# Expert feed-forward, causal linear attention and second expert feed-forward

A Trainium2 kernel in raw Bass, and a series of changes to it. Each change is traced through the code, then its result is given.

The kernel routes tokens through a gated expert feed-forward, runs causal linear attention, then a second expert feed-forward, for 8 sequences of 1024 tokens with 512 features. SP, PE, ACT, DVE and Pool each run their own instruction queue, and only semaphores order the queues; `Engine.wait_ge` leaves out a wait whose count that queue has already met. The attention loop handles 64 tiles of 128 tokens over steps `n` from -2 to 71, with different stages of neighbouring tiles in the same step. PE accumulates in the eight banks of `ps`; bank 3 holds the attention output, which is split into a rounded part `ATH` and a remainder `ATL` for the output projection into bank 0. Bank 1 is shared by the query transposes, the gate transposes and logits of the second feed-forward, and its merge steps.

## The inputs

The reference program's inputs, by name, type and shape:

~~~text
L0_attn_x: float32 [8, 1024, 512]
L0_attn_Wq: float32 [512, 512]
L0_attn_bq: float32 [512]
L0_attn_Wk: float32 [512, 512]
L0_attn_bk: float32 [512]
L0_attn_Wv: float32 [512, 512]
L0_attn_bv: float32 [512]
L0_attn_Wo: float32 [512, 512]
L0_attn_bo: float32 [512]
L0_ffn_gate_w: float32 [32, 512]
L0_ffn_gate_b: float32 [32]
L0_ffn_w1: float32 [32, 513, 2048]
L0_ffn_w2: float32 [32, 2049, 512]
~~~

## The kernel

This version passes the check below. Parts that the changes do not touch are left out, as marked.

~~~python
import concourse.bass as bass
from concourse import mybir
from contextlib import ExitStack
class Engine:
    def __init__(self, eng):
        self.eng, self.met = eng, {}
    def wait_ge(self, sem, value):
        if value > self.met.get(id(sem), 0):
            self.eng.wait_ge(sem, value)
            self.met[id(sem)] = value
    def dma_start(self, out, in_):
        return self.eng.dma_start(out, in_)
def macaron_block(nc, x, Wq, bq, Wk, bk, Wv, bv, Wo, bo, gate_w, gate_b, w1, w2, out):
    F = mybir.dt.float32
    R = mybir.dt.float32r
    ALU = mybir.AluOpType
    ACT = mybir.ActivationFunctionType
    AX = mybir.AxisListType
    B, S, D, E, H = 8, 1024, 512, 32, 2048
    NT = B * S // 128
    LOWEST = -3.4028234663852886e38
    EPS = 1e-5
    xtd = nc.dram_tensor("xt_scratch", (B * S // 512, 128, 4, 512), F).ap()
    pd = nc.dram_tensor("p_scratch", (NT, 128, 3, D), F).ap()
    XW = D + E
    xmd = nc.dram_tensor("x2_weight_scratch", (B * S, XW), F).ap()
# ... lines 27 to 31 left out
    with ctx:
        SIZE = 57040
        CUT = 38272
        big = ctx.enter_context(nc.sbuf_tensor("big", [128, CUT], F))
        big2 = ctx.enter_context(nc.sbuf_tensor("big2", [128, SIZE - CUT], F))
        base = nc.sbuf_base - 4 * SIZE
        ps = ctx.enter_context(nc.psum_tensor("ps", [128, 8, 512], F))
        def sem(name):
            return ctx.enter_context(nc.semaphore(name))
        class Area:
            def __init__(self, at):
                self.at = at
            def take(self, n):
                self.at += n
                assert self.at <= CUT or self.at - n >= CUT
                return big[:, self.at - n:self.at] if self.at <= CUT else big2[:, self.at - n - CUT:self.at - CUT]
        SLOT = 4096
# ... lines 49 to 52 left out
        M = [a.take(2048).rearrange("p (h t) -> p h t", h=2) for _ in range(2)]
        MG = a.take(1120).rearrange("p (k c) -> p k c", k=4)
        SEL = a.take(288)
        assert a.at == CUT
        O = a.take(1024).rearrange("p (g n) -> p g n", g=2)
        b_at = a.at
        B1, B2 = a.take(512), a.take(512)
        IDN, TRI = a.take(128), a.take(128)
        tri_at = a.at
        a.take(256)
        GT = a.take(128).rearrange("p (k e) -> p k e", k=4)
        BK, BO = a.take(512), a.take(512)
        sm_at = a.at
        SM = a.take(384)
        wo_at = a.at
        WO = a.take(2048).rearrange("p (k n) -> p k n", k=4)
        os_at = a.at
        OS = [a.take(512) for _ in range(8)]
        hid_at = a.at
        HG = [a.take(512) for _ in range(2)]
        PT = [a.take(512) for _ in range(2)]
        ht_at = a.at
        HT = [a.take(512) for _ in range(4)]
# ... lines 76 to 79 left out
        MT = a.take(256).rearrange("p (c e) -> p c e", c=8)
        assert a.at <= SIZE
        def at(p, n):
            t = Area(p)
            return t.take(n)
        ring = [at(SLOT * i, SLOT) for i in range(8)]
        def halves(name, p, n):
            return nc.alloc_sbuf_tensor_at(name, [128, n], R, offset=base + 4 * p)[:, :]
        WTH = [halves(f"wth{m}", w_at + 2048 * m, 2048).rearrange("p (k n) -> p k n", k=4) for m in range(3)]
        WTL = [halves(f"wtl{m}", w_at + 6144 + 2048 * m, 2048).rearrange("p (k n) -> p k n", k=4) for m in range(3)]
        XTH = [halves(f"xth{i}", xs_at + 512 * i, 512).rearrange("p (k t) -> p k t", k=4) for i in range(2)]
        XTL = [halves(f"xtl{i}", xs_at + 1024 + 512 * i, 512).rearrange("p (k t) -> p k t", k=4) for i in range(2)]
        OCH = [halves(f"och{i}", oc_at + 512 * i, 512).rearrange("p (k t) -> p k t", k=4) for i in range(2)]
        OCL = [halves(f"ocl{i}", oc_at + 1024 + 512 * i, 512).rearrange("p (k t) -> p k t", k=4) for i in range(2)]
        WOH, WOL = (halves(f"wo{i}", xg_at + 2048 * i, 2048).rearrange("p (k n) -> p k n", k=4) for i in range(2))
        KH, KL, ATH, ATL = (halves(f"s{i}", wo_at + 512 * i, 512) for i in range(4))
        UPTO, AFTER = (halves(f"tri{i}", tri_at + 128 * i, 128) for i in range(2))
        XG = [at(xg_at + 2048 * i, 2048).rearrange("p (k t) -> p k t", k=4) for i in range(2)]
        pst_at = os_at + 1024
        PST = [at(pst_at + 1536 * i, 1536).rearrange("p (u n) -> p u n", u=3) for i in range(2)]
        WST = [at(p, 2048).rearrange("p (k n) -> p k n", k=4) for p in (oc_at, pst_at)]
        OC = HG
        OW = [at(hid_at + 1024 + 512 * i, 512) for i in range(6)]
        s = Area(0)
        MS = [s.take(1024) for _ in range(2)]
        X1 = [s.take(512) for _ in range(4)]
        PB = [s.take(1536).rearrange("p (u n) -> p u n", u=3) for _ in range(2)]
        X2, AT = s.take(512), s.take(512)
        PB += [s.take(1536).rearrange("p (u n) -> p u n", u=3) for _ in range(2)]
        QT, KT = s.take(512), s.take(512)
        ST = s.take(2048).rearrange("p (r n) -> p r n", r=4)
        XT3A = [s.take(512).rearrange("p (k t) -> p k t", k=4) for _ in range(2)]
        L = [at(xs_at, 1024), s.take(1024)]
        assert s.at == 4 * SLOT
        n3 = Area(hid_at)
        NX = 13
        XN3 = [n3.take(512) for _ in range(NX)]
        KV = [n3.take(128) for _ in range(2)]
# ... lines 118 to 120 left out
        PR = B1
        g1 = Area(oc_at)
        GW = g1.take(512)[0:32, :]
        PR3 = [g1.take(512), B2]
        BQ = g1.take(512)
        XT4 = [at(p, 2048).rearrange("p (k t) -> p k t", k=4) for p in (wo_at, hid_at, ht_at)]
        XLA = [at(p, 2048).rearrange("p (t d) -> p t d", t=4) for p in (*range(w_at, m_at, 2048), os_at, os_at + 2048)]
        NX4 = len(XLA)
        TILES = [[XLA[n // 4][:, n % 4, :] for n in range(4 * NX4)], XN3]
        XS = [at(wo_at + XW * i, XW) for i in range(11)] + [at(xs_at + XW * i, XW) for i in range(5)]
        PICK, RANK = M[0][:, 0, :], M[0][:, 1, :]
        WT = [BK[:, 32 * i:32 * i + 32] for i in range(16)]
        ST6 = [SM[:, 8 * i:8 * i + 6] for i in range(4)]
        MV = [SM[:, 32 + 4 * i:34 + 4 * i] for i in range(4)]
        VE = [SM[:, 48 + i:49 + i] for i in range(4)]
        RS = [SM[:, 52 + i:53 + i] for i in range(4)]
        NHALF = SM[:, 56:57]
        GB = SM[:, 57:58]
        HALF = SM[:, 58:59]
        T8 = SM[:, 64:72]
        NMX = SM[:, 72:73]
        SUM = SM[:, 73:74]
        NM = [SM[:, 76 + i:77 + i] for i in range(2)]
        RSUM = SM[:, 74:75]
        DEN = SM[:, 80:96]
        RDEN = SM[:, 96:112]
        MVG = [SM[:, 112 + 8 * i:120 + 8 * i].rearrange("p (t m) -> p t m", m=2) for i in range(2)]
        VEG, RSG, NMG = ([SM[:, p + 4 * i:p + 4 + 4 * i] for i in range(2)] for p in (128, 136, 144))
        STD = SM[:, 160:224]
        BVT = SM[:, 224:228]
# ... lines 151 to 153 left out
        NONE = SM[:, 240:248]
        EARLIER = SM[:, 256:384]
        IDX = nc.alloc_sbuf_tensor_at("idx", [128, 16], mybir.dt.uint32, offset=base + 4 * (sm_at + 160))[:, :]
        SX1 = [SM[:, 6 + 8 * i:7 + 8 * i] for i in range(2)]
        SQ1 = [SM[:, 22 + 8 * i:23 + 8 * i] for i in range(2)]
        NG = NT // 4
        def sem(name):
            return ctx.enter_context(nc.semaphore(name))
        def sems(name, n):
            return [sem(f"{name}{i}") for i in range(n)]
# ... lines 164 to 177 left out
                             "s_pr3", "s_mend", "s_mg"))
        s_used, s_hg, s_htT, s_ht, s_pt, s_sel, s_o = (sem(n) for n in (
            "s_used", "s_hg", "s_htT", "s_ht", "s_pt", "s_sel", "s_o"))
        s_wT, s_wth, s_wtl, s_bo, s_bo2, s_xsh, s_xsl, s_pu, s_pea, s_ped = (sem(n) for n in (
            "s_wT", "s_wth", "s_wtl", "s_bo", "s_bo2", "s_xsh", "s_xsl", "s_pu", "s_pea", "s_ped"))
        s_oc, s_ocT, s_och, s_ocl, s_ow, s_os = (sem(n) for n in (
            "s_oc", "s_ocT", "s_och", "s_ocl", "s_ow", "s_os"))
        s_c, s_x1, s_tk, s_tqv, s_x1sq, s_x1ve, s_x1rs, s_x1b = (sem(n) for n in (
            "s_c", "s_x1", "s_tk", "s_tqv", "s_x1sq", "s_x1ve", "s_x1rs", "s_x1b"))
        s_eb, s_qb, s_qe, s_ke, s_v, s_ktT, s_kt, s_qtT, s_qt, s_S, s_st, s_av, s_at = (sem(n) for n in (
            "s_eb", "s_qb", "s_qe", "s_ke", "s_v", "s_ktT", "s_kt", "s_qtT", "s_qt", "s_S", "s_st", "s_av", "s_at"))
        s_kh, s_kl, s_after, s_ath, s_atl, s_woh, s_wol = (sem(n) for n in (
            "s_kh", "s_kl", "s_after", "s_ath", "s_atl", "s_woh", "s_wol"))
        s_upto, s_pr, s_red, s_rcp, s_qn, s_kv, s_kva, s_nm = (sem(n) for n in (
            "s_upto", "s_pr", "s_red", "s_rcp", "s_qn", "s_kv", "s_kva", "s_nm"))
        s_op, s_x2, s_x2sq, s_x2ve, s_x2rs, s_x2n, s_g3T, s_xt3, s_lg3, s_L3, s_fin, s_fout = (
            sem(n) for n in ("s_op", "s_x2", "s_x2sq", "s_x2ve", "s_x2rs", "s_x2n", "s_g3T", "s_xt3", "s_lg3",
                             "s_L3", "s_fin", "s_fout"))
        def slot_of(g):
            return g % 4 if g < 4 * E else (4, 5, 6, 7, 2, 0, 1, 3)[g % 8]
# ... lines 198 to 203 left out
        def xt4_on_dve(n):
            g, j = n // 4, n % 4
            return j == 3 or (j == 1 and g % 2 == 0)
        on_dve = [sum(xt4_on_dve(m) for m in range(n)) for n in range(NT + 1)]
        def kvs(n):
            return 7 * (n // 8) + min(n % 8, 7)
        def groups(k):
            return max(0, min((k - 1) // 4, NT // 4))
        def steps(k, first):
            return 8 + max(0, min((k - first) // 8 + 1, B))
        def quad(b):
            return slice(32 * (b % 4), 32 * (b % 4) + 32)
        def h4(t):
            return t.rearrange("p (g n) -> p g n", g=4)
        def batch(g, after):
            b = (g - after) // 2
            return [b] if (g - after) % 2 == 0 and 0 <= b < B else []
        def load_done(g):
            return d_xg[g % NX4], 16 * (g // NX4 + 1)
        def mm(o, l, r, start, stop):
            return nc.tensor.matmul(o, l, r, start=start, stop=stop, skip_group_check=True)
        def transpose4(k, src):
            for j in range(4):
                t = nc.tensor.transpose(ps[:, k, 128 * j:128 * j + 128], src[:, 128 * j:128 * j + 128], IDN[:, :])
            return t
        def tt(o, p, q, op):
            return nc.vector.tensor_tensor(o, p, q, op)
        def consts_pool(pool):
            n = 0
            for o, v in ((IDN, 0.0), (TRI, 1.0), (HALF, 0.5), (NHALF, -0.5), (MG[:, :, 256:280], 0.0)):
                pool.wait_ge(s_cst, n)
                nc.gpsimd.memset(o, v).then_inc(s_cst, 1)
                n += 1
            def select(t, pattern, cm, base, op, fill):
                nc.gpsimd.affine_select(out=t, in_=t, compare_op=op, fill=fill, base=base, pattern=pattern,
                                        channel_multiplier=cm).then_inc(s_cst, 1)
# ... lines 240 to 243 left out
        def select_pool(pool):
            pool.wait_ge(s_ht0, 4)
            nc.gpsimd.memset(SEL, 0.0).then_inc(s_selc, 1)
            for q in range(4):
                for v in range(4):
# ... lines 249 to 252 left out
        def hidden_pool(pool, p):
# ... lines 254 to 259 left out
            for v in range(4):
                pool.wait_ge(s_ht0, 4 * p + v)
                nc.gpsimd.memset(HT[v], 0.0).then_inc(s_ht0, 1)
        def keybias_pool(pool):
            pool.wait_ge(d_bias, 16 * 11)
            pool.wait_ge(s_rs4, NG)
            nc.gpsimd.tensor_tensor(BK, BK, BQ, ALU.add).then_inc(s_bk, 1)
        def consts_act(act):
            act.wait_ge(s_cst, 7)
            nc.scalar.copy(UPTO, TRI).then_inc(s_tri, 1)
            nc.scalar.activation(AFTER, TRI, ACT.Identity, scale=-1.0, bias=1.0).then_inc(s_tri, 1)
        def topk_max(dve, e):
            R_ = quad(e % 8)
            if e < 8:
                dve.wait_ge(s_L4, 2 * e + 2)
            else:
                dve.wait_ge(s_L3, 8 * (e - 8) + 8)
            nc.vector.max(T8[R_, :], L[e // 8][R_, :]).then_inc(s_top, 1)
        def topk_replace(dve, e):
            R_, b, m = quad(e % 8), e % 8, e // 8
            dve.wait_ge(s_top, 4 * e + 1)
            nc.vector.match_replace(M[m][R_, b // 4, :], T8[R_, :], L[e // 8][R_, :], LOWEST).then_inc(s_top, 1)
            nc.vector.tensor_scalar(NMX[R_, :], T8[R_, 0:1], -1.0, None, ALU.mult).then_inc(s_top, 1)
        def topk_mask(dve, e):
            R_, b, m = quad(e % 8), e % 8, e // 8
            W = M[m][R_, b // 4, :]
            dve.wait_ge(s_top, 4 * e + 2)
            tt(W, L[e // 8][R_, :], W, ALU.not_equal).then_inc(s_top, 1)
        def topk_exp(act, e):
            R_ = quad(e % 8)
            act.wait_ge(s_top, 4 * e + 4)
            nc.scalar.activation(L[e // 8][R_, :], L[e // 8][R_, :], ACT.Exp, bias=NMX[R_, :], accum_out=SUM[R_, :]).then_inc(s_exp, 1)
        def topk_weights(dve, e):
            R_, b, m = quad(e % 8), e % 8, e // 8
            W = M[m][R_, b // 4, :]
            dve.wait_ge(s_exp, e + 1)
            nc.vector.reciprocal(RSUM[R_, :], SUM[R_, :]).then_inc(s_rsum, 1)
            dve.wait_ge(s_rsum, e + 1)
            nc.vector.scalar_tensor_tensor(out=W, in0=L[e // 8][R_, :], scalar=RSUM[R_, :], in1=W, op0=ALU.mult,
                                           op1=ALU.mult).then_inc(s_wt, 1)
        def merge_transpose_pe(pe, e, k):
            b, m = e % 8, e // 8
            q = 32 * (b % 4)
            pe.wait_ge(s_wt, e + 1)
            for c in range(8):
                t = nc.tensor.transpose(ps[:, k, 32 * c:32 * c + 32],
                                        M[m][q:q + 32, b // 4, 128 * c:128 * c + 128], IDN[q:q + 32, q:q + 32])
            t.then_inc(s_mtr, 1)
        def merge_transpose_act(act, e, k):
            act.wait_ge(s_mtr, e + 1)
            act.wait_ge(s_mtok, e)
            if e > 8:
                act.wait_ge(d_mt, 16 * (e - 8))
            nc.scalar.copy(MT, ps[:, k, 0:256].rearrange("p (c e) -> p c e", c=8)).then_inc(s_mt, 1)
        def merge_tokens_pe(pe, e, k):
            b, m = e % 8, e // 8
# ... lines 316 to 321 left out
        def merge_tokens_act(act, e, k):
            act.wait_ge(s_mtok, e + 1)
            act.wait_ge(s_mend, e)
            nc.scalar.copy(PR3[e // 8], ps[:, k, :]).then_inc(s_pr3, 1)
        def merge_end_pe(pe, e, k):
            pe.wait_ge(s_pr3, e + 1)
            for j in range(4):
                t = nc.tensor.transpose(ps[:, k, 128 * j:128 * j + 128],
                                        PR3[e // 8].rearrange("p (c k) -> p k c", k=4)[:, j, :], IDN[:, :])
            t.then_inc(s_mend, 1)
        def merge_end_dve(dve, e, k):
            dve.wait_ge(s_mend, e + 1)
            if e >= 8:
                dve.wait_ge(s_used, 4 * E - 2)
            nc.vector.tensor_reduce(
                MG[:, :, 0:256].rearrange("p k (e b) -> p k e b", b=8)[:, :, :, e % 8],
                ps[:, k, :].rearrange("p (k q e) -> p k e q", k=4, q=4), AX.X, ALU.add).then_inc(s_mg, 1)
# ... lines 339 to 342 left out
            def load_x(g):
                sp.dma_start(XLA[g % NX4], xs[4 * g:4 * g + 4].rearrange("t p d -> p t d")).then_inc(d_xg[g % NX4], 16)
# ... lines 345 to 396 left out
        def gate_act(act):
            act.wait_ge(s_gwT, 1)
            nc.scalar.copy(GT, ps[:, 0, 0:128].rearrange("p (k e) -> p k e", k=4)).then_inc(s_gt, 1)
            for g in range(-2, NG + 5):
                for j in range(4):
# ... lines 402 to 487 left out
        def load_b1(sp):
            for j in range(4):
                sp.dma_start(B1[32 * j:32 * j + 32, :], w1[:, 512, 512 * j:512 * j + 512]).then_inc(d_b1, 16)
        def load_b2(sp):
            for j in range(4):
                sp.dma_start(B2[32 * j:32 * j + 32, :], w2[:, 2048, :]).then_inc(d_b2, 16)
        def load_biases(sp):
            load_b1(sp)
            load_b2(sp)
            for t_, s_ in ((BQ, bq), (BK, bk), (BO, bo)):
                sp.dma_start(t_, s_.partition_broadcast(128)).then_inc(d_bias, 16)
            for g in range(4):
                sp.dma_start(BVT[:, g:g + 1], bv[128 * g:128 * g + 128].rearrange("(p a) -> p a", a=1)).then_inc(d_bias, 16)
        def load_weight(sp, m):
            if m < 2:
                sp.wait_ge(s_mg, 8)
                sp.wait_ge(s_bk, 1)
            else:
                sp.wait_ge(s_wT, 4 * m - 4)
            sp.dma_start(WST[m % 2], (Wq, Wk, Wv, Wo)[m].rearrange("(o p) i -> p o i", p=128)).then_inc(d_wst[m % 2], 16)
        def load_xg(sp, h):
            sp.wait_ge(s_mtok, 4)
            sp.wait_ge(s_xsl, 4 * h - 4)
            sp.wait_ge(d_xts[h % 3], 16 * (h // 3 + 1))
            sp.dma_start(XG[h % 2], xtd[h]).then_inc(d_xgl[h % 2], 16)
        def store_mt(sp, b):
            sp.wait_ge(s_mt, 8 + b + 1)
            sp.dma_start(xmd[S * b:S * b + S, D:XW].rearrange("(c p) e -> p c e", p=128), MT).then_inc(d_mt, 16)
# ... lines 516 to 582 left out
        def scatter_pe(pe, p, G):
            pe.wait_ge(s_selc, 17)
            pe.wait_ge(s_pt, 8 * p + G + 1)
            for half in range(2):
                off = 128 * half + 28 - 4 * G
                t = mm(ps[:, 6 + half, :], SEL[:, off:off + 128], PT[G % 2], G == 0, G == 7)
            t.then_inc(s_sel, 1)
# ... lines 590 to 654 left out
        def weights_act(act):
            act.wait_ge(d_xts[0], 16 * 6)
            for u in range(16):
                m, kt = u // 4, u % 4
                act.wait_ge(s_wT, u + 1)
                nc.scalar.copy(WTH[m][:, kt, :] if m < 3 else WO[:, kt, :], ps[:, 2 + u % 2, :]).then_inc(s_wth, 1)
        def weights_dve(dve):
            for u in range(12):
                m, kt = u // 4, u % 4
                dve.wait_ge(s_wth, u + 1)
                tt(WTL[m][:, kt, :], ps[:, 2 + u % 2, :], WTH[m][:, kt, :].bitcast(F), ALU.subtract).then_inc(s_wtl, 1)
            dve.wait_ge(s_bo, 1)
            tt(BO, ps[:, 2, :], BO, ALU.add).then_inc(s_bo2, 1)
        def split_act(act, t):
            h = t // 4
            act.wait_ge(d_xgl[h % 2], 16 * (h // 2 + 1))
            act.wait_ge(s_pu, 3 * t - 3)
            nc.scalar.copy(XTH[t % 2], XG[h % 2][:, :, 128 * (t % 4):128 * (t % 4) + 128]).then_inc(s_xsh, 1)
        def split_dve(dve, t):
            h = t // 4
            dve.wait_ge(s_xsh, t + 1)
            dve.wait_ge(s_pu, 3 * t - 3)
            tt(XTL[t % 2], XG[h % 2][:, :, 128 * (t % 4):128 * (t % 4) + 128], XTH[t % 2].bitcast(F),
               ALU.subtract).then_inc(s_xsl, 1)
        def ahead_pe(pe, t):
            if t == 0:
# ... lines 681 to 695 left out
        def store_act(act, t):
            act.wait_ge(s_pea, 2 * t + 2)
            act.wait_ge(s_ped, t + 1)
            act.dma_start(pd[t], PST[t % 2]).then_inc(d_pst[t % 2], 16)
# ... lines 700 to 718 left out
        def center_dve(dve):
# ... lines 720 to 725 left out
            for h in range(2):
                dve.wait_ge(s_oc, h + 3)
                nc.vector.tensor_scalar(OC[h], O[:, h, :], MV[h][:, 0:1], 0.5, ALU.subtract, ALU.mult).then_inc(s_oc, 1)
            ahead_dve(dve, NT - 1)
            for h in range(2):
                dve.wait_ge(s_och, h + 1)
                tt(OCL[h], ps[:, 4 + h, :].rearrange("p (k t) -> p k t", k=4), OCH[h].bitcast(F),
                   ALU.subtract).then_inc(s_ocl, 1)
        def center_pe(pe):
            for h in range(2):
                pe.wait_ge(s_oc, h + 5)
                pe.wait_ge(s_pt, 8)
                transpose4(4 + h, OC[h]).then_inc(s_ocT, 1)
        def center_act(act):
            for h in range(2):
                act.wait_ge(s_ocT, h + 1)
                nc.scalar.copy(OCH[h], ps[:, 4 + h, :].rearrange("p (k t) -> p k t", k=4)).then_inc(s_och, 1)
        def outer_pe(pe, v):
            h, u = v // 3, v % 3
# ... lines 745 to 751 left out
        def outer_act(act, v):
            act.wait_ge(s_ow, v + 1)
            nc.scalar.copy(OW[v], ps[:, v % 2, :]).then_inc(s_os, 1)
        def outer_sp(sp, h):
            sp.wait_ge(s_o, 2)
# ... lines 757 to 764 left out
        def attention_sp(sp):
            def load_x1(n):
                sp.dma_start(X1[n % 4], xs[n]).then_inc(d_x1[n % 4], 16)
            def load_p(n):
                sp.wait_ge(d_pst[n % 2], 16 * (n // 2 + 1))
                sp.dma_start(PB[n % 4], pd[n]).then_inc(d_pb[n % 4], 16)
            def load_m(b):
                for u in range(4):
                    sp.dma_start(MS[b % 2][32 * u:32 * u + 32, :], M[0][quad(b), b // 4, :]).then_inc(d_ms[b % 2], 16)
# ... lines 774 to 787 left out
            for n in range(-2, NT + 2):
# ... lines 789 to 797 left out
                if 0 <= n and n + 4 < NT:
                    sp.wait_ge(s_av, n + 1)
                    load_p(n + 4)
                m = n + 2
# ... lines 802 to 808 left out
                if n == NT:
                    sp.wait_ge(s_pr, NT)
                    load_b1(sp)
            sp.wait_ge(s_av, NT)
            sp.wait_ge(s_op, NT)
            load_chunk(sp, 4 * E + 3)
# ... lines 815 to 828 left out
        def attention_pe(pe):
            def bank1(k):
                pe.wait_ge(s_L3, 4 * groups(k))
                pe.wait_ge(s_mt, steps(k, 12))
                pe.wait_ge(s_pr3, steps(k, 14))
                pe.wait_ge(s_mg, steps(k, 15))
# ... lines 835 to 839 left out
            for n in range(-2, NT + 8):
                live = 0 <= n < NT
                c, i = n % 8, n % 4
                if live:
                    pe.wait_ge(s_kt, n + 1)
                    pe.wait_ge(s_qt, n + 1)
                    pe.wait_ge(s_st, n)
                    for s_ in (s_x1sq, s_tk, s_tqv):
                        pe.wait_ge(s_, min(n + 2, NT))
                    for g in range(4):
                        for r in range(4):
                            R_ = slice(32 * r, 32 * r + 32)
                            t = mm(ps[:, 4 + r, 128 * g:128 * g + 128], h4(KT)[R_, g, :], h4(QT)[R_, g, :], True, True)
                            if g == 3:
                                t.then_inc(s_S, 1)
                if 0 <= n - 2 < NT:
                    pe.wait_ge(s_x2n, n - 1)
                    pe.wait_ge(s_qt, min(n + 1, NT))
                    pe.wait_ge(s_xt3, n - 2)
                    bank1(n - 1)
                    transpose4(1, XN3[(n - 2) % NX]).then_inc(s_g3T, 1)
                if 0 <= n - 1 < NT:
                    pe.wait_ge(s_atl, n)
                    for g in range(4):
                        t = mm(ps[:, 0, :], h4(ATL)[:, g, :], WOH[:, g, :], False, g == 3)
                    t.then_inc(s_op, 1)
                if live and c < 7:
                    pe.wait_ge(s_v, n + 1)
                    pe.wait_ge(s_at, n)
                    for g in range(4):
                        for r in range(4):
                            at_ = 128 * g + 32 * r
                            t = mm(ps[32 * r:32 * r + 32, 3, 32 * g:32 * g + 32], PB[i][:, 1, at_:at_ + 32],
                                   PB[i][:, 2, at_:at_ + 32], True, True)
                    t.then_inc(s_kv, 1)
                if 0 <= n + 1 < NT:
                    pe.wait_ge(s_pr, n + 1)
                    pe.wait_ge(s_kh, n + 2)
                    mm(ps[:, 2, :], UPTO, KH, (n + 1) % 8 == 0, False)
                if n >= 5 and n % 4 == 1 and n - 2 < NT:
                    pe.wait_ge(s_xt3, n - 1)
                    for k in range(4):
                        for j in range(4):
                            t = mm(ps[32 * j:32 * j + 32, 1, 0:128], GT[:, k, :], XT3[j][:, k, :], k == 0, k == 3)
                    t.then_inc(s_lg3, 1)
                if n >= 12 and c in (4, 6, 7):
                    pe.wait_ge(s_xt3, min(n - 1, NT))
                    bank1(n - 1)
                if n >= 12 and c == 4:
                    merge_transpose_pe(pe, 8 + (n - 12) // 8, 1)
                if n >= 14 and c == 6:
                    merge_tokens_pe(pe, 8 + (n - 14) // 8, 1)
                if n >= 15 and c == 7:
                    merge_end_pe(pe, 8 + (n - 15) // 8, 1)
                if 0 <= n + 1 < NT:
                    pe.wait_ge(s_kl, n + 2)
                    mm(ps[:, 2, :], UPTO, KL, False, False).then_inc(s_upto, 1)
                if live:
                    pe.wait_ge(s_at, n)
                    pe.wait_ge(s_kva, kvs(n + 1))
                    if c:
                        for g in range(4):
                            for r in range(4):
                                R_ = slice(32 * r, 32 * r + 32)
                                mm(ps[R_, 3, 128 * g:128 * g + 128], KV[c % 2][R_, 32 * g:32 * g + 32],
                                   h4(QT)[R_, g, :], g == 0, False)
                    pe.wait_ge(s_v, n + 1)
                    pe.wait_ge(s_st, n + 1)
                    for g in range(4):
                        for r in range(4):
                            o = ps[32 * r:32 * r + 32, 3, 128 * g:128 * g + 128]
                            t = mm(o, PB[i][:, 2, 128 * g + 32 * r:128 * g + 32 * r + 32],
                                   h4(ST[:, r, :])[:, g, :], c == 0, True)
                    t.then_inc(s_av, 1)
                m = n + 2
                if m < NT:
                    if live:
                        pe.wait_ge(s_st, n + 1)
                    for s_ in (s_x1sq, s_tk, s_tqv):
                        pe.wait_ge(s_, n + 2)
# ... lines 920 to 929 left out
                if 0 <= m < NT:
                    if m == 0:
                        pe.wait_ge(s_os, 6)
                    pe.wait_ge(s_ke, m + 1)
                    pe.wait_ge(s_x2sq, m - 1)
                    transpose4(0, PB[m % 4][:, 1, :]).then_inc(s_ktT, 1)
                    if m % 8 < 7:
                        pe.wait_ge(s_pr, m + 1)
                        mm(ps[:, 2, :], AFTER, KH, False, False)
                        mm(ps[:, 2, :], AFTER, KL, False, False).then_inc(s_after, 1)
                    pe.wait_ge(s_qn, m + 1)
                    pe.wait_ge(s_xt3, n - 1)
                    bank1(n)
                    transpose4(1, PB[m % 4][:, 0, :]).then_inc(s_qtT, 1)
                if live:
                    pe.wait_ge(s_kt, min(n + 2, NT))
                    pe.wait_ge(s_x2sq, n)
                    pe.wait_ge(s_ath, n + 1)
                    for g in range(4):
                        mm(ps[:, 0, :], h4(ATH)[:, g, :], WOH[:, g, :], g == 0, False)
                        mm(ps[:, 0, :], h4(ATH)[:, g, :], WOL[:, g, :], False, False)
        def attention_act(act):
            center_act(act)
            act.wait_ge(s_xsl, NT)
            nc.scalar.copy(WOH, WO).then_inc(s_woh, 1)
            for v in range(6):
                outer_act(act, v)
            act.wait_ge(s_bk, 1)
            nc.scalar.activation(BK, BK, ACT.Exp).then_inc(s_eb, 1)
            for n in range(-2, NT + 8):
                live = 0 <= n < NT
# ... lines 961 to 967 left out
                if live:
                    act.wait_ge(s_qtT, n + 1)
                    act.wait_ge(s_av, n)
                    nc.scalar.copy(QT, ps[:, 1, :]).then_inc(s_qt, 1)
                if 0 <= n - 2 < NT:
                    t = n - 2
                    act.wait_ge(s_nm, t + 1)
                    if t >= NX:
                        act.wait_ge(s_mtok, 8 + (t - NX) // 8 + 1)
                    nc.scalar.activation(XN3[t % NX], X2, ACT.Identity, bias=NM[t % 2],
                                         scale=RS[2 + t % 2]).then_inc(s_x2n, 1)
                if nxt:
                    act.wait_ge(s_tqv, m + 1)
                    act.wait_ge(s_x1rs, m + 1)
                    nc.scalar.activation(PB[m % 4][:, 0, :], PB[m % 4][:, 0, :], ACT.Exp,
                                         scale=RS[m % 2]).then_inc(s_qe, 1)
                    act.wait_ge(s_tk, m + 1)
                    nc.scalar.activation(PB[m % 4][:, 1, :], PB[m % 4][:, 1, :], ACT.Exp,
                                         scale=RS[m % 2]).then_inc(s_ke, 1)
                    act.wait_ge(s_ke, m + 1)
                    act.wait_ge(s_wol, 1)
                    act.wait_ge(s_upto, m)
                    act.wait_ge(s_after, kvs(m))
                    nc.scalar.copy(KH, PB[m % 4][:, 1, :]).then_inc(s_kh, 1)
                if n >= 11 and c == 3:
                    topk_exp(act, 8 + (n - 11) // 8)
                if 0 <= n - 2 < NT:
                    act.wait_ge(s_g3T, n - 1)
                    act.wait_ge(s_lg3, (n - 2) // 4)
                    nc.scalar.copy(XT3[(n - 2) % 4], ps[:, 1, :].rearrange("p (k t) -> p k t", k=4)).then_inc(s_xt3, 1)
                if nxt:
                    nc.scalar.activation(PB[m % 4][:, 2, :], PB[m % 4][:, 2, :], ACT.Identity,
                                         scale=RS[m % 2]).then_inc(s_v, 1)
                if n >= 12 and c == 4:
                    merge_transpose_act(act, 8 + (n - 12) // 8, 1)
                if 0 <= n - 1 < NT:
                    t = n - 1
                    act.wait_ge(s_x2, t + 1)
                    act.wait_ge(s_x2ve, t - 1)
                    nc.scalar.activation(ps[:, 0, :], X2, ACT.Square, bias=SX2[t % 2], scale=-float(D),
                                         accum_out=SQ2[t % 2]).then_inc(s_x2sq, 1)
                if n >= 14 and c == 6:
                    merge_tokens_act(act, 8 + (n - 14) // 8, 1)
                if n >= 5 and n % 4 == 1 and n - 2 < NT:
                    t = n - 2
                    q = 32 * (t // 8 % 4)
                    act.wait_ge(s_lg3, t // 4 + 1)
                    act.wait_ge(s_wt, 8 + t // 8 - 3)
                    for j in range(4):
                        at_ = 128 * ((t - 3 + j) % 8)
                        nc.scalar.activation(L[1][q:q + 32, at_:at_ + 128], ps[32 * j:32 * j + 32, 1, 0:128],
                                             ACT.Identity, bias=GB[32 * j:32 * j + 32, :]).then_inc(s_L3, 1)
                if live:
                    act.wait_ge(s_av, n + 1)
                    act.wait_ge(s_atl, n)
                    nc.scalar.copy(AT, ps[:, 3, :]).then_inc(s_at, 1)
                    act.wait_ge(s_at, n + 1)
                    act.wait_ge(s_op, n)
                    nc.scalar.copy(ATH, AT).then_inc(s_ath, 1)
                if nxt:
                    act.wait_ge(s_ktT, m + 1)
                    act.wait_ge(s_S, 4 * m)
                    nc.scalar.copy(KT, ps[:, 0, :]).then_inc(s_kt, 1)
        def attention_dve(dve):
            center_dve(dve)
            dve.wait_ge(s_woh, 1)
            tt(WOL, WO, WOH.bitcast(F), ALU.subtract).then_inc(s_wol, 1)
            SCORES = ps[:, 4:8, :].rearrange("p r (g t) -> p (r g) t", g=4)
            MASKED = ST.rearrange("p r (g t) -> p (r g) t", g=4)
            for n in range(-2, NT + 8):
                live = 0 <= n < NT
                c = n % 8
                if live:
                    dve.wait_ge(s_S, 4 * n + 4)
                    dve.wait_ge(s_av, n)
                    tt(MASKED, SCORES, TRI.unsqueeze(1).broadcast_to([128, 16, 128]), ALU.mult).then_inc(s_st, 1)
                if live and c < 7:
                    dve.wait_ge(s_kv, kvs(n) + 1)
                    if c:
                        dve.wait_ge(s_kva, kvs(n))
                        tt(KV[(c + 1) % 2], ps[:, 3, 0:128], KV[c % 2], ALU.add).then_inc(s_kva, 1)
                    else:
                        nc.vector.tensor_copy(KV[1], ps[:, 3, 0:128]).then_inc(s_kva, 1)
# ... lines 1051 to 1060 left out
                if 0 <= m < NT:
                    dve.wait_ge(s_upto, m + 1)
                    dve.wait_ge(s_qb, m + 1)
                    tt(PR, ps[:, 2, :], PB[m % 4][:, 0, :], ALU.mult).then_inc(s_pr, 1)
                    dve.wait_ge(s_pr, m + 1)
                    nc.vector.tensor_reduce(DEN, PR.rearrange("p (h d) -> p h d", h=16), AX.X, ALU.add).then_inc(s_red, 1)
                    dve.wait_ge(s_red, m + 1)
                    dve.wait_ge(s_qn, m)
                    nc.vector.reciprocal(RDEN, DEN).then_inc(s_rcp, 1)
                if n >= 10 and c == 2:
# ... lines 1071 to 1076 left out
                if m < NT:
                    dve.wait_ge(s_c, m + 1)
                    dve.wait_ge(d_x1[m % 4], 16 * (m // 4 + 1))
                    dve.wait_ge(s_x1sq, m - 1)
                    nc.vector.scalar_tensor_tensor(out=X1[m % 4], in0=ps[:, 7, :], scalar=0.5, in1=X1[m % 4],
                                                   op0=ALU.mult, op1=ALU.add,
                                                   accum_out=SX1[m % 2]).then_inc(s_x1, 1)
                    dve.wait_ge(d_pb[m % 4], 16 * (m // 4 + 1))
                    tt(PB[m % 4][:, 0::2, :], ps[:, 4:7:2, :], PB[m % 4][:, 0::2, :], ALU.add).then_inc(s_tqv, 1)
                    tt(PB[m % 4][:, 1, :], ps[:, 5, :], PB[m % 4][:, 1, :], ALU.add).then_inc(s_tk, 1)
                if n >= 10 and c == 2:
                    topk_mask(dve, 8 + (n - 10) // 8)
                if n >= 9 and c == 1:
                    topk_max(dve, 8 + (n - 9) // 8)
        def attention_pool(pool):
            pool.wait_ge(s_bo2, 1)
            pool.wait_ge(s_eb, 1)
            for n in range(-2, NT + 1):
                m = n - 1
                if 0 <= m < NT:
                    pool.wait_ge(s_x2sq, m + 1)
                    pool.wait_ge(s_x1b, min(n + 2, NT))
                    nc.gpsimd.tensor_scalar(VE[2 + m % 2], SQ2[m % 2], 1.0 / D ** 3, EPS, ALU.mult,
                                            ALU.add).then_inc(s_x2ve, 1)
                    pool.wait_ge(s_x2ve, m + 1)
                    pool.wait_ge(s_x2n, m - 1)
                    nc.gpsimd.tensor_tensor(RS[2 + m % 2], VE[2 + m % 2], NHALF, ALU.pow).then_inc(s_x2rs, 1)
                q = n + 1
                if 0 <= q < NT:
                    Q3 = PB[q % 4][:, 0, :].rearrange("p (h d) -> p h d", h=16)
                    pool.wait_ge(s_rcp, q + 1)
                    pool.wait_ge(s_x1b, min(n + 2, NT))
                    pool.wait_ge(s_x2rs, n)
                    nc.gpsimd.tensor_tensor(Q3, Q3, RDEN.unsqueeze(2).broadcast_to([128, 16, 32]),
                                            ALU.mult).then_inc(s_qn, 1)
                if 0 <= m < NT:
                    pool.wait_ge(s_qn, min(n + 2, NT))
                    pool.wait_ge(s_x2rs, m + 1)
                    nc.gpsimd.tensor_scalar(NM[m % 2], SX2[m % 2], RS[2 + m % 2], -1.0 / D, ALU.mult,
                                            ALU.mult).then_inc(s_nm, 1)
                if 0 <= n < NT:
                    pool.wait_ge(s_ath, n + 1)
                    pool.wait_ge(s_nm, n)
                    pool.wait_ge(s_qn, min(n + 2, NT))
                    nc.gpsimd.tensor_tensor(ATL, AT, ATH.bitcast(F), ALU.subtract).then_inc(s_atl, 1)
                m = n + 2
                if m < NT:
                    j = m % 4
                    pool.wait_ge(s_x1sq, m + 1)
                    pool.wait_ge(s_atl, n + 1)
                    pool.wait_ge(s_qn, n + 2)
                    nc.gpsimd.tensor_scalar(VE[m % 2], SQ1[m % 2], 1.0 / D ** 3, EPS, ALU.mult,
                                            ALU.add).then_inc(s_x1ve, 1)
                    pool.wait_ge(s_x1ve, m + 1)
                    for s_ in (s_ke, s_qe, s_v):
                        pool.wait_ge(s_, m - 1)
                    nc.gpsimd.tensor_tensor(RS[m % 2], VE[m % 2], NHALF, ALU.pow).then_inc(s_x1rs, 1)
                    pool.wait_ge(s_qe, m + 1)
                    pool.wait_ge(s_x1rs, m + 1)
                    nc.gpsimd.tensor_tensor(PB[j][:, 0, :], PB[j][:, 0, :], BK, ALU.mult).then_inc(s_qb, 1)
                    pool.wait_ge(s_kh, m + 1)
                    pool.wait_ge(s_qb, m + 1)
                    nc.gpsimd.tensor_tensor(KL, PB[j][:, 1, :], KH.bitcast(F), ALU.subtract).then_inc(s_kl, 1)
                    pool.wait_ge(s_kl, m + 1)
                    nc.gpsimd.tensor_tensor(X1[j], X1[j], BO, ALU.add).then_inc(s_x1b, 1)
        def rank_pool(pool):
            pool.wait_ge(s_c, NT)
            nc.gpsimd.iota(RANK, [[1, S]], base=1, channel_multiplier=0,
                           allow_small_or_imprecise_dtypes=True).then_inc(s_rank, 1)
            pool.wait_ge(s_rank, 1)
            nc.gpsimd.memset(EARLIER, 1.0).then_inc(s_rank, 1)
            pool.wait_ge(s_rank, 2)
            nc.gpsimd.affine_select(out=EARLIER, in_=EARLIER, compare_op=ALU.is_ge, fill=0.0, base=-1,
                                    pattern=[[1, 128]], channel_multiplier=-1).then_inc(s_rank, 1)
            for q in range(3):
                pool.wait_ge(s_rank, 3 + q)
                nc.gpsimd.memset(EARLIER[32 * q:32 * q + 32, 32 * q + 32:128], 0.0).then_inc(s_rank, 1)
            for h in range(2):
                for q in range(4):
                    pool.wait_ge(s_rank, 6 + 4 * h + q)
                    nc.gpsimd.memset(ROW0[h][32 * q:32 * q + 32, :], float(S * (4 * h + q) - 1)).then_inc(s_rank, 1)
        def pick_dve(dve, h):
            dve.wait_ge(s_c, NT)
            if h:
                dve.wait_ge(s_own, 4)
            nc.vector.tensor_scalar(PICK, M[1][:, h, :], 0.0, None, ALU.not_equal).then_inc(s_own, 1)
        def rank_pe(pe, h):
            pe.wait_ge(s_rank, 14)
            pe.wait_ge(s_own, 7 * h + 1)
            for i in range(2):
                t = mm(ps[:, 2 + i, :], EARLIER, PICK[:, 512 * i:512 * i + 512], True, True)
            t.then_inc(s_cnt, 1)
        def rank_dve(dve, h):
            n = 7 * h
            dve.wait_ge(s_cnt, h + 1)
            for i in range(2):
                P_ = PICK[:, 512 * i:512 * i + 512]
                nc.vector.scalar_tensor_tensor(out=P_, in0=ps[:, 2 + i, :], scalar=0.0, in1=P_, op0=ALU.is_equal,
                                               op1=ALU.mult).then_inc(s_own, 1)
            dve.wait_ge(s_own, n + 3)
            tt(PICK, PICK, RANK, ALU.mult).then_inc(s_own, 1)
            dve.wait_ge(s_own, n + 4)
            nc.vector.max(T8, PICK).then_inc(s_own, 1)
# ... lines 1180 to 1195 left out
        def weight_dve(dve, i):
            dve.wait_ge(d_pick[i // 8], 16 * 8)
            nc.vector.transpose(WT[i], XS[i][:, D:XW]).then_inc(s_twt, 1)
        def final_pe(pe):
            pe.wait_ge(s_twt, 16)
            for i in range(16):
# ... lines 1202 to 1204 left out
                for q in range(4):
                    R_ = slice(32 * q, 32 * q + 32)
                    t = mm(ps[R_, i % 4, :], WT[i][R_, :], O[R_, h, :], True, True)
                t.then_inc(s_fin, 1)
        def final_dve(dve):
            for i in range(16):
                dve.wait_ge(s_fin, i + 1)
                nc.vector.scalar_tensor_tensor(out=XS[i][:, 0:D], in0=ps[:, i % 4, :], scalar=0.5,
                                               in1=XS[i][:, 0:D], op0=ALU.mult, op1=ALU.add).then_inc(s_fout, 1)
# ... lines 1214 to 1223 left out
        def _(eng):
            sp = Engine(eng)
            gate_sp(sp)
            experts_sp(sp, 0)
            attention_sp(sp)
            experts_sp(sp, 1)
# ... lines 1230 to 1243 left out
        def _(eng):
            act = Engine(eng)
            consts_act(act)
            gate_act(act)
            experts_act(act, 0)
            attention_act(act)
            experts_act(act, 1)
        @block.vector
        def _(eng):
            dve = Engine(eng)
            gate_dve(dve)
            experts_dve(dve, 0)
            attention_dve(dve)
            experts_dve(dve, 1)
            final_dve(dve)
        @block.tensor
        def _(eng):
            pe = Engine(eng)
            gate_pe(pe)
            experts_pe(pe, 0)
            attention_pe(pe)
            experts_pe(pe, 1)
            final_pe(pe)
_INS = ["x", "Wq", "bq", "Wk", "bk", "Wv", "bv", "Wo", "bo"]
_FFN = ["gate_w", "gate_b", "w1", "w2"]
def kernel(**inputs):
# ... lines 1270 to 1275 left out
    for name in ["L0_attn_" + n for n in _INS] + ["L0_ffn_" + n for n in _FFN]:
        a = _np.ascontiguousarray(inputs[name])
        arrays[f"in_{name}"] = a
        args.append(nc.dram_tensor(f"in_{name}", a.shape, _mybir.dt.from_np(a.dtype), kind="ExternalInput").ap())
    out = nc.dram_tensor("out_x", (8, 1024, 512), _mybir.dt.float32, kind="ExternalOutput").ap()
# ... lines 1281 to 1284 left out
~~~

## The check

Each version is built for the chip and then run in the instruction-level simulator with its race detector on. The run must end, and the outputs must be finite and agree with the reference within bounds. A version can fail by a data race (a PSUM bank conflict among them), a semaphore race, a deadlock, NaN or inf, wrong values, a read of memory that it has not written, or a refusal by the build. The simulator fills memory that was never written with NaN and refuses most reads of bytes that still belong to an earlier tile.

## Change 1, to the kernel above

~~~diff
--- before.py
+++ after.py
@@ -865,7 +865,7 @@
                     t.then_inc(s_op, 1)
                 if live and c < 7:
                     pe.wait_ge(s_v, n + 1)
-                    pe.wait_ge(s_at, n)
+                    pe.wait_ge(s_atl, n)
                     for g in range(4):
                         for r in range(4):
                             at_ = 128 * g + 32 * r
@@ -1084,6 +1084,9 @@
                     dve.wait_ge(d_pb[m % 4], 16 * (m // 4 + 1))
                     tt(PB[m % 4][:, 0::2, :], ps[:, 4:7:2, :], PB[m % 4][:, 0::2, :], ALU.add).then_inc(s_tqv, 1)
                     tt(PB[m % 4][:, 1, :], ps[:, 5, :], PB[m % 4][:, 1, :], ALU.add).then_inc(s_tk, 1)
+                if live:
+                    dve.wait_ge(s_ath, n + 1)
+                    tt(ATL, ps[:, 3, :], ATH.bitcast(F), ALU.subtract).then_inc(s_atl, 1)
                 if n >= 10 and c == 2:
                     topk_mask(dve, 8 + (n - 10) // 8)
                 if n >= 9 and c == 1:
@@ -1114,16 +1117,11 @@
                     pool.wait_ge(s_x2rs, m + 1)
                     nc.gpsimd.tensor_scalar(NM[m % 2], SX2[m % 2], RS[2 + m % 2], -1.0 / D, ALU.mult,
                                             ALU.mult).then_inc(s_nm, 1)
-                if 0 <= n < NT:
-                    pool.wait_ge(s_ath, n + 1)
-                    pool.wait_ge(s_nm, n)
-                    pool.wait_ge(s_qn, min(n + 2, NT))
-                    nc.gpsimd.tensor_tensor(ATL, AT, ATH.bitcast(F), ALU.subtract).then_inc(s_atl, 1)
                 m = n + 2
                 if m < NT:
                     j = m % 4
                     pool.wait_ge(s_x1sq, m + 1)
-                    pool.wait_ge(s_atl, n + 1)
+                    pool.wait_ge(s_nm, n)
                     pool.wait_ge(s_qn, n + 2)
                     nc.gpsimd.tensor_scalar(VE[m % 2], SQ1[m % 2], 1.0 / D ** 3, EPS, ALU.mult,
                                             ALU.add).then_inc(s_x1ve, 1)
~~~

The subtraction that fills `ATL` moves from `attention_pool` to `attention_dve`, where it reads `ps[:, 3, :]` instead of `AT`, and one PE wait and one Pool wait change semaphore. Two things are to be checked: whether every later PE write to `ps[:, 3, :]` follows that read, including where `c` is 7, and whether DVE's wait on `s_ath` can be met without DVE's own later work.

In step `n` DVE reads `ps[:, 3, :]` and raises `s_atl` to n+1. In PE's next step the `ATL` matmul block waits for exactly that count, and it has no test of `c`. The `KV` product under `c < 7` and the output block that ends in `s_av` stand below it in the same queue. So when `c` is 7 one bank 3 writer is skipped, and the other still follows the read. ACT's copy into `AT` finishes before `s_ath` rises, because ACT waits for `s_at` n+1 in between, so ACT and DVE never read the bank together.

For `s_ath` n+1 ACT needs `s_av` n+1, `s_atl` n and `s_op` n. `s_av` rests on `s_st` and `s_kva`, raised at the top of DVE's step `n`; `s_atl` n is the previous step's subtraction. Below the new lines DVE has `topk_mask` and `topk_max`; `topk_exp` at `c == 3` waits for the mask of `c == 2`, one step back. `s_op` n also frees `ATL` for rewriting. Pool's new count, `s_nm` n, comes from its own `NM` statement just above.

Verdict: it passes the check.

Result: the version passed the check.

## Change 2, on top of change 1

~~~diff
--- before.py
+++ after.py
@@ -895,7 +895,7 @@
                     pe.wait_ge(s_kl, n + 2)
                     mm(ps[:, 2, :], UPTO, KL, False, False).then_inc(s_upto, 1)
                 if live:
-                    pe.wait_ge(s_at, n)
+                    pe.wait_ge(s_atl, n)
                     pe.wait_ge(s_kva, kvs(n + 1))
                     if c:
                         for g in range(4):
@@ -1020,10 +1020,8 @@
                 if live:
                     act.wait_ge(s_av, n + 1)
                     act.wait_ge(s_atl, n)
-                    nc.scalar.copy(AT, ps[:, 3, :]).then_inc(s_at, 1)
-                    act.wait_ge(s_at, n + 1)
                     act.wait_ge(s_op, n)
-                    nc.scalar.copy(ATH, AT).then_inc(s_ath, 1)
+                    nc.scalar.copy(ATH, ps[:, 3, :]).then_inc(s_ath, 1)
                 if nxt:
                     act.wait_ge(s_ktT, m + 1)
                     act.wait_ge(s_S, 4 * m)
~~~

The copy into `AT` and its `s_at` increment are removed, `ATH` is copied straight from `ps[:, 3, :]`, and a PE wait on `s_at` becomes one on `s_atl`. Two things are to be checked: whether no remaining wait needs `s_at` to rise, and whether `s_atl` alone holds PE's next writes to `ps[:, 3, :]` behind the reads by both ACT and DVE.

In the version it starts from, the printed waits on `s_at` are PE's `pe.wait_ge(s_at, n)` in the output block and ACT's `act.wait_ge(s_at, n + 1)`. The diff takes out both together with the only printed increment. The `ATH` copy keeps `s_av` n+1, `s_atl` n and `s_op` n, so no printed wait asks `s_at` to rise.

In step `n` ACT reads bank 3 and raises `s_ath` to n+1 on completion. DVE waits for that count, reads the same bank and raises `s_atl` to n+1. That one count therefore stands behind both reads. In step n+1 PE meets it in the `ATL` block, ahead of the `KV` product and of the output block.

`ATH` is rewritten only after `s_atl` n, which covers DVE's read, and `s_op` n, raised by the last `ATL` matmul. The `ATH` matmuls were issued earlier, and the Trainium skill's TensorE page says matmuls complete in program order. `AT` was a float32 copy of the bank, so the values do not change.

Verdict: it passes the check.

Result: the version passed the check.

## Change 3, to the kernel above

~~~diff
--- before.py
+++ after.py
@@ -876,7 +876,7 @@
                     pe.wait_ge(s_pr, n + 1)
                     pe.wait_ge(s_kh, n + 2)
                     mm(ps[:, 2, :], UPTO, KH, (n + 1) % 8 == 0, False)
-                if n >= 5 and n % 4 == 1 and n - 2 < NT:
+                if n > 0 and n % 4 == 1 and n - 2 < NT:
                     pe.wait_ge(s_xt3, n - 1)
                     for k in range(4):
                         for j in range(4):
@@ -1008,7 +1008,7 @@
                                          accum_out=SQ2[t % 2]).then_inc(s_x2sq, 1)
                 if n >= 14 and c == 6:
                     merge_tokens_act(act, 8 + (n - 14) // 8, 1)
-                if n >= 5 and n % 4 == 1 and n - 2 < NT:
+                if n > 0 and n % 4 == 1 and n - 2 < NT:
                     t = n - 2
                     q = 32 * (t // 8 % 4)
                     act.wait_ge(s_lg3, t // 4 + 1)
~~~

The condition on the gate-logit matmuls in `attention_pe` and on the matching `L[1]` copies in `attention_act` changes from `n >= 5` to `n > 0`, which adds a pass at `n` equal to 1. Two things are to be checked: whether every `XT3` tile read in that pass has been written, and whether the waits on `s_lg3` and `s_L3` still name the groups they guard.

At `n` equal to 1 PE's `pe.wait_ge(s_xt3, n - 1)` has the value 0, which `Engine.wait_ge` drops. The pass then reads `XT3[j]` for `j` 0 to 3. The tiles are written by `nc.scalar.copy(XT3[(n - 2) % 4], ...)` under `0 <= n - 2 < NT`, first at `n` equal to 2. That copy waits for `s_g3T` 1, raised by PE's own transposes of step 2, which stand later in PE's queue. So no tile can be written before the pass reads it. `XT3A` supplies two tiles, inside `big`; the lines that place the others are left out. Where a tile lies over bytes last written through a separate tensor, the simulator refuses the read.

The counts are a second fault. With `t` equal to -1 ACT waits for `s_lg3` 0, each later pass waits for one group too few, and `s_L3` runs four ahead. The read comes first: PE's pass stands one matmul behind its `s_kh` wait, while ACT's copies stand behind two more 512-wide activations after the `KH` copy.

Verdict: it reads memory that it has not written, or goes out of bounds.

Result: the version read memory that it had not written, or went out of bounds.

~~~text
RuntimeError: Attempt to read data for sbuf tensor big2 (id: 7) accessed memory that's potentially conflicting with
  - och1_60 (line 87, 
~~~

## Change 4, to the kernel above

~~~diff
--- before.py
+++ after.py
@@ -1008,7 +1008,7 @@
                                          accum_out=SQ2[t % 2]).then_inc(s_x2sq, 1)
                 if n >= 14 and c == 6:
                     merge_tokens_act(act, 8 + (n - 14) // 8, 1)
-                if n >= 5 and n % 4 == 1 and n - 2 < NT:
+                if n > 0 and n % 4 == 1 and n - 2 < NT:
                     t = n - 2
                     q = 32 * (t // 8 % 4)
                     act.wait_ge(s_lg3, t // 4 + 1)
~~~

The condition on the copies from `ps[:, 1, :]` into `L[1]` in `attention_act` changes from `n >= 5` to `n > 0`, while the matmul condition in `attention_pe` stays. Two things are to be checked: whether each pass of copies has finished logits in bank 1 and a wait that orders it, and whether the `s_L3` counts awaited by `bank1` and `topk_max` still match the logits written.

At `n` equal to 1 ACT has `t` equal to -1, so `act.wait_ge(s_lg3, t // 4 + 1)` asks for 0 and is dropped. PE's first logits come at step 5, so these four copies read what the query transposes left in bank 1.

In PE's step 1 the next writer of bank 1 is `transpose4(1, PB[m % 4][:, 0, :])`. Its `m` is 2, because `AFTER` there multiplies the same `KH` of n+1 as `UPTO`. It follows `s_ke` 3, `s_x2sq` 1 and `s_qn` 3; `s_xt3` 0 and `bank1(1)`, where `groups(1)` is 0, add nothing. The last ACT instruction so covered is the `Square` that raises `s_x2sq` to 1, directly before the new copies. Nothing holds the transposes behind the copies. The Trainium skill's PSUM page makes such a read and write of one bank and quadrant at the same time a collision, so a chip can be harmed too.

The extra four counts would also let `topk_max` pass `s_L3` 8 after step 5 instead of 9, but the bank conflict already occurs in step 1.

Verdict: it fails with a data race.

Result: the version failed with a data race.

~~~text
PsumBankConflict: PSUM bank conflict (core 0): PE WRITE(ps) and the earlier Activation READ(ps) both use PSUM bank 1, partitions 0-31, and nothing orders them: the earlier instruction is Activation instruction #492 and engine PE is only synchronized with Activation instructions through #491. Two engines may not access one 2048-byte PSUM bank within the same 32-partition quadrant at the same time, reads included and whether or not their bytes overlap (here partitions 0-31 on Activation and 0-127 on PE): the bank is one single-ported RAM per partition and the hardware does not arbitrate. On trn2 the NEFF runs to completion and NRT reports TRAINIUM_NC_ERROR_TYPE_PSUM_COLLISION (NRT_EXEC_COMPLETED_WITH_ERR, code 1004), a colliding read can return corrupted data and a colliding Activation or DVE write is mostly dropped; measured for every pairing of a PE write, an Activation read or write and a DVE read or write in one block, clean across quadrants and across banks. Order the two with a semaphore wait, or put them on different banks. (neuron-cc's scheduler fences such pairs, in a pass concourse does not run; Tile serializes the accesses to each PSUM bank.)
[cut]
~~~

## Change 5, on top of change 2

~~~diff
--- before.py
+++ after.py
@@ -184,8 +184,8 @@
             "s_oc", "s_ocT", "s_och", "s_ocl", "s_ow", "s_os"))
         s_c, s_x1, s_tk, s_tqv, s_x1sq, s_x1ve, s_x1rs, s_x1b = (sem(n) for n in (
             "s_c", "s_x1", "s_tk", "s_tqv", "s_x1sq", "s_x1ve", "s_x1rs", "s_x1b"))
-        s_eb, s_qb, s_qe, s_ke, s_v, s_ktT, s_kt, s_qtT, s_qt, s_S, s_st, s_av, s_at = (sem(n) for n in (
-            "s_eb", "s_qb", "s_qe", "s_ke", "s_v", "s_ktT", "s_kt", "s_qtT", "s_qt", "s_S", "s_st", "s_av", "s_at"))
+        s_eb, s_qb, s_qe, s_ke, s_v, s_ktT, s_kt, s_qtT, s_qt, s_S, s_st, s_av = (sem(n) for n in (
+            "s_eb", "s_qb", "s_qe", "s_ke", "s_v", "s_ktT", "s_kt", "s_qtT", "s_qt", "s_S", "s_st", "s_av"))
         s_kh, s_kl, s_after, s_ath, s_atl, s_woh, s_wol = (sem(n) for n in (
             "s_kh", "s_kl", "s_after", "s_ath", "s_atl", "s_woh", "s_wol"))
         s_upto, s_pr, s_red, s_rcp, s_qn, s_kv, s_kva, s_nm = (sem(n) for n in (
@@ -1119,7 +1119,7 @@
                 if m < NT:
                     j = m % 4
                     pool.wait_ge(s_x1sq, m + 1)
-                    pool.wait_ge(s_nm, n)
+                    pool.wait_ge(s_atl, n + 1)
                     pool.wait_ge(s_qn, n + 2)
                     nc.gpsimd.tensor_scalar(VE[m % 2], SQ1[m % 2], 1.0 / D ** 3, EPS, ALU.mult,
                                             ALU.add).then_inc(s_x1ve, 1)
~~~

The semaphore `s_at` is no longer allocated, and in `attention_pool` the wait on `s_nm` before the `VE[m % 2]` computation becomes a wait on `s_atl` for `n + 1`. Two things are to be checked: whether that `s_atl` count can be reached without Pool work placed after the wait, and whether the Pool accesses around `NM` stay ordered without the `s_nm` wait.

At Pool's step `n` the changed wait follows `s_x1sq` n+3, and from step 0 on, where its count is above 0, the `Q3` statement above it has already waited for `s_rcp` n+2, so DVE is past its reciprocal for index n+1. What DVE has left before the `ATL` subtraction, apart from lines left out under `c == 2` and after, are the `X1`, `s_tqv` and `s_tk` statements and the wait for `s_ath` n+1; their printed waits name no Pool semaphore. ACT reaches `ATH` of step `n` after scaling index n+1, which takes `s_x1rs` n+2, and PE's `s_av` n+1 takes `s_kl` n+2. Pool raised both in step n-1, so no later Pool work is needed.

The Trainium skill's GPSIMD page says consecutive Pool instructions are no barrier between cores, so `NM` may be in flight here. The block below writes `VE[m % 2]` and `RS[m % 2]`, columns 48, 49, 52 and 53 of `SM`; `NM` is 76 and 77. `NM` and its `RS` operand are rewritten two steps later, behind `s_x2n` n. ACT raised that after waiting for `s_nm` n, which proves this `NM` instruction complete.

Verdict: it passes the check.

Result: the version passed the check.
